# A change to a kernel

A Trainium2 kernel in Tile for eight cores. Each change is traced through the code before it is run; then its result is given, and at the end why.

## The inputs

From the reference program:

~~~python
kernel_name = 'mk_macaron_d1_jaxref_r8_3621d6'
_drawn_inputs = setup_float32
def setup_float32(seed: int=0):
    np.random.seed(seed)
    _w = jnp.asarray
    def _L0_attn_setup():
        import jax, jax.numpy as jnp
        import numpy as np
        B, N, DE, H, DH = (2, 128, 128, 16, 64)
        DK = H * DH
        MIN_EXP = -30.0
        EPS = 0.0001
        key = jax.random.key(0)
        ks = jax.random.split(key, 8)
        def g(i, shape, sc=1.0):
            return jax.random.normal(ks[i], shape, jnp.float32) * sc
        freqs = 10000.0 ** (-np.arange(DH // 2, dtype=np.float64) / (DH // 2))
        omega = jnp.asarray(np.tile(freqs[None, :], (H, 1)), jnp.float32)
        return {'x': g(0, (B, N, DE)), 'Wq': g(1, (DE, 2 * DK), 1.0 / np.sqrt(DE)), 'Wk': g(2, (DE, 2 * DK), 1.0 / np.sqrt(DE)), 'Wv': g(3, (DE, 2 * DK), 1.0 / np.sqrt(DE)), 'Wo': g(4, (2 * DK, DE), 1.0 / np.sqrt(2 * DK)), 'omega': omega, 'mu_raw': g(5, (H,)) - 2.0, 'sigma_raw': g(6, (H,)), 'eta_raw': jnp.ones((H,), jnp.float32), 'gamma_raw': jnp.ones((H,), jnp.float32), 'tau': jnp.ones((H,), jnp.float32), 'nu_raw': jnp.ones((H,), jnp.float32) * 4.0}
    _L0_attn_in = _L0_attn_setup()
    def _L0_ffn_setup():
        import jax, jax.numpy as jnp
        import numpy as np
        B, S, D = (4, 256, 128)
        E, K = (8, 2)
        H = 176
        key = jax.random.key(0)
        kx, kr, k1, k2, k3 = jax.random.split(key, 5)
        s = 0.02
        return {'x': jax.random.normal(kx, (B, S, D), dtype=jnp.float32), 'w_router': jax.random.normal(kr, (E, D), dtype=jnp.float32) * s, 'w1': jax.random.normal(k1, (E, D, H), dtype=jnp.float32) * s, 'w2': jax.random.normal(k2, (E, H, D), dtype=jnp.float32) * s, 'w3': jax.random.normal(k3, (E, D, H), dtype=jnp.float32) * s}
    _L0_ffn_in = _L0_ffn_setup()
    _d = {'L0_attn_x': _L0_attn_in['x'], 'L0_attn_Wq': _L0_attn_in['Wq'], 'L0_attn_Wk': _L0_attn_in['Wk'], 'L0_attn_Wv': _L0_attn_in['Wv'], 'L0_attn_Wo': _L0_attn_in['Wo'], 'L0_attn_omega': _L0_attn_in['omega'], 'L0_attn_mu_raw': _L0_attn_in['mu_raw'], 'L0_attn_sigma_raw': _L0_attn_in['sigma_raw'], 'L0_attn_eta_raw': _L0_attn_in['eta_raw'], 'L0_attn_gamma_raw': _L0_attn_in['gamma_raw'], 'L0_attn_tau': _L0_attn_in['tau'], 'L0_attn_nu_raw': _L0_attn_in['nu_raw'], 'L0_ffn_w_router': _L0_ffn_in['w_router'], 'L0_ffn_w1': _L0_ffn_in['w1'], 'L0_ffn_w2': _L0_ffn_in['w2'], 'L0_ffn_w3': _L0_ffn_in['w3']}
    _x0 = _d['L0_attn_x']
    _d['L0_attn_x'] = jax.random.normal(jax.random.fold_in(jax.random.key(0), 1), (8, 512, 128), dtype=_x0.dtype)
    del _x0
    return _d
def setup_float32(seed=0):
    import zlib
    import numpy as np
    out = dict(_drawn_inputs(seed))
    spreads = {'L0_attn_eta_raw': (1.0, 0.6),
     'L0_attn_gamma_raw': (1.0, 0.6),
     'L0_attn_tau': (1.0, 0.2),
     'L0_attn_nu_raw': (4.0, 0.6)}
    factors = {'L0_ffn_w_router': 8.0, 'L0_ffn_w1': 8.0, 'L0_ffn_w2': 8.0, 'L0_ffn_w3': 8.0}
    for name, (base, spread) in spreads.items():
        noise = np.random.default_rng([zlib.crc32(name.encode()), seed]).standard_normal(out[name].shape)
        drawn = base * np.exp(spread * noise) if base else spread * noise
        out[name] = jnp.asarray(drawn.astype(out[name].dtype))
    for name, factor in factors.items():
        out[name] = (out[name] * factor).astype(out[name].dtype)
    return out
def setup_inputs():
    return {k: jnp.asarray(v).astype(jnp.bfloat16) for k, v in setup_float32(0).items()}
~~~

## The kernel

This version passes the check below. Lines that stand in the diff are not repeated here, as marked.

~~~python
import math
import concourse.bass as bass
import concourse.tile as tile
from concourse import mybir
A = mybir.ActivationFunctionType
O = mybir.AluOpType
F32, BF, F32R, I32 = mybir.dt.float32, mybir.dt.bfloat16, mybir.dt.float32r, mybir.dt.int32
GROUPS = [list(range(8))]
C8 = ("core_a", "core_b", "hbm")
NG = 4
MAGIC = 12582912.0
TWO_PI = 2.0 * math.pi
PI_HI = 6.28125
PI_LO = TWO_PI - PI_HI
def input_shard_spec():
    spec = {"L0_attn_x": (None, C8, None), "L0_attn_omega": (C8, None)}
    for n in ("mu_raw", "sigma_raw", "eta_raw", "gamma_raw", "tau", "nu_raw"):
        spec["L0_attn_" + n] = (C8,)
    return spec
def kernel(tc, ins, outs):
    nc = tc.nc
    V, S, P, T = nc.vector, nc.scalar, nc.gpsimd, nc.tensor
# ... lines 23 to 32 stand in the diff
        pm = es.enter_context(tc.tile_pool(name="pm", bufs=2, space=bass.MemoryType.PSUM))
        py = es.enter_context(tc.tile_pool(name="py", bufs=1, space=bass.MemoryType.PSUM))
        def mmt(shape, dtype=F32, name="mm"):
            return pm.tile(shape, dtype, name=name, tag="mm")
        xb = cst.tile([128, NG, 128], BF, name="xb")
        xflat = x[:, :, :].rearrange("(g b) f d -> (b f) g d", g=NG)
        for g in range(NG):
# ... lines 40 to 51 stand in the diff
        w1 = cst.tile([128, 8, 176], BF, name="w1")
# ... lines 53 to 59 stand in the diff
        wkk = cst.tile([128, 2, 128], BF, name="wkk")
        wv = cst.tile([128, 2, 128], BF, name="wv")
        wo = cst.tile([128, 2, 128], BF, name="wo")
        for t, n in ((wq, "Wq"), (wkk, "Wk"), (wv, "Wv")):
            nc.sync.dma_start(out=t[:], in_=ins["L0_attn_" + n][:, :].rearrange("d (c k) -> d c k", c=2)[:, :, bass.ds(pid * 128, 128)])
        nc.sync.dma_start(out=wo[:], in_=ins["L0_attn_Wo"][:, :].rearrange("(c k) d -> k c d", c=2)[bass.ds(pid * 128, 128), :, :])
        identf = cst.tile([128, 128], F32, name="identf")
        identb = cst.tile([128, 128], BF, name="identb")
        P.memset(identf[:], 0.0)
        P.affine_select(out=identf[:], in_=identf[:], pattern=[[-1, 128]], compare_op=O.not_equal, fill=1.0, base=0, channel_multiplier=1)
        V.tensor_copy(identb[:], identf[:])
        mask = cst.tile([128, 128], F32, name="mask")
        P.memset(mask[:], 0.0)
        P.affine_select(out=mask[:], in_=mask[:], pattern=[[-1, 128]], compare_op=O.is_ge, fill=-1e20, base=0, channel_multiplier=1)
        sel = cst.tile([128, 2, 2], BF, name="sel")
        V.memset(sel[:], 0.0)
# ... lines 76 to 91 stand in the diff
        S.activation(em[:], pf[:, 0, :], A.Exp, scale=-1.0)
        V.tensor_scalar(em[:], em[:], 1.0, None, O.add)
        mu = cst.tile([128, 2], F32, name="mu")
        V.reciprocal(mu[:], em[:])
        V.tensor_scalar(mu[:], mu[:], 1e-4, None, O.add)
        sp = cst.tile([128, 4, 2], F32, name="sp")
        ab = cst.tile([128, 4, 2], F32, name="ab")
        S.activation(ab[:], pf[:, 1:5, :], A.Abs)
        S.activation(ab[:], ab[:], A.Exp, scale=-1.0)
        S.activation(ab[:], ab[:], A.Ln, bias=1.0)
        V.scalar_tensor_tensor(out=sp[:], in0=pf[:, 1:5, :], scalar=0.0, in1=ab[:], op0=O.max, op1=O.add)
        rmu = cst.tile([128, 2], F32, name="rmu")
        V.reciprocal(rmu[:], mu[:])
        nA = cst.tile([128, 2], F32, name="nA")
        V.scalar_tensor_tensor(out=nA[:], in0=sp[:, 0, :], scalar=-0.5, in1=rmu[:], op0=O.mult, op1=O.mult)
        AB = cst.tile([128, 2], F32, name="AB")
        V.tensor_tensor(out=AB[:], in0=sp[:, 1, :], in1=sp[:, 2, :], op=O.add)
        V.tensor_tensor(out=AB[:], in0=AB[:], in1=nA[:], op=O.subtract)
        nlnu = cst.tile([128, 2], F32, name="nlnu")
        S.activation(nlnu[:], sp[:, 3, :], A.Ln)
        V.tensor_scalar(nlnu[:], nlnu[:], -1.0, None, O.mult)
        coef = cst.tile([128, 2], F32, name="coef")
        V.tensor_scalar(coef[:], sp[:, 3, :], 64.0, -0.5, O.add, O.mult)
        V.tensor_tensor(out=coef[:], in0=coef[:], in1=pf[:, 5, :], op=O.mult)
        cz = cst.tile([128, 2], F32, name="cz")
        V.tensor_scalar(cz[:], coef[:], 0.0, -1e-12, O.is_equal, O.mult)
        V.tensor_tensor(out=coef[:], in0=coef[:], in1=cz[:], op=O.add)
        rc = cst.tile([128, 2], F32, name="rc")
        V.reciprocal(rc[:], coef[:])
        rc32 = cst.tile([128, 2], F32, name="rc32")
        V.tensor_scalar(rc32[:], rc[:], -32.0, None, O.mult)
        nmu = cst.tile([128, 2], F32, name="nmu")
        V.tensor_scalar(nmu[:], mu[:], -1.0, None, O.mult)
# ... lines 125 to 134 stand in the diff
            e2 = wk1.tile([128, 512], F32, name="e2")
            S.activation(e2[:], cl[:, 0, :], A.Exp, scale=2.0)
            lv = wk1.tile([128, 512], F32, name="lv")
            S.activation(lv[:], e2[:], A.Ln, scale=nA[:, hs], bias=AB[:, hs])
# ... lines 139 to 254 stand in the diff
                for j, (w, scl) in enumerate(((wq, 1.0), (wkk, -2.0))):
                    p1 = mmt([128, 512])
                    T.matmul(p1[:], w[:, c, :], xt)
                    S.activation(QK[:, c, j, :], p1[:], A.Copy, scale=scl)
            Vp = wk.tile([128, 4, 256], BF, name="Vp")
            for half in range(2):
                p1 = mmt([128, 512])
                for k in range(2):
                    J = 2 * half + k
                    T.matmul(p1[:, 256 * k : 256 * k + 256], xt[:, 128 * J : 128 * J + 128], M[:])
# ... lines 265 to 270 stand in the diff
                    for c in range(2):
# ... lines 272 to 277 stand in the diff
                    P.tensor_tensor(
                        out=DG[:, h, j, :, :],
                        in0=identf[:].unsqueeze(1).to_broadcast([128, 4, 128]),
# ... lines 281 to 350 stand in the diff
~~~

## The check

Each version is built for the chip and then run in the instruction-level simulator with its race detector on. The run must end, and the outputs must be finite and agree with the reference within bounds. A version can fail by a data race, a semaphore race, a deadlock, NaN or inf, wrong values, a read of memory that it has not written, or a refusal by the build. The simulator fills memory that was never written with NaN and refuses most reads of bytes that still belong to an earlier tile. Tile gives a tile its slot at its first write; tiles of one tag take their slots in the order in which the code first writes them, while other ready work may be reordered; a deadlock over slots is found when the kernel is built.

## Change 1, to the kernel above

~~~diff
--- before.py
+++ after.py
@@ -23,10 +23,13 @@
     out = outs[0]
     x = ins["L0_attn_x"]
     from contextlib import ExitStack
+    ACT = mybir.EngineType.Activation
     with ExitStack() as es:
+        es.enter_context(tc.manual_schedule(engines={ACT}))
         cst = es.enter_context(tc.tile_pool(name="cst", bufs=1))
         wk = es.enter_context(tc.tile_pool(name="wk", bufs=2))
         wk1 = es.enter_context(tc.tile_pool(name="wk1", bufs=1))
+        fw = es.enter_context(tc.tile_pool(name="fw", bufs=1))
         wk3 = es.enter_context(tc.tile_pool(name="wk3", bufs=3))
         px = es.enter_context(tc.tile_pool(name="px", bufs=3, space=bass.MemoryType.PSUM))
         pt = es.enter_context(tc.tile_pool(name="pt", bufs=2, space=bass.MemoryType.PSUM))
@@ -40,12 +43,12 @@
             nc.sync.dma_start(out=xb[:, g, :], in_=x[2 * g : 2 * g + 2, :, :].rearrange("b f d -> (b f) d"))
         prm = cst.tile([128, 6, 2], BF, name="prm")
         for k, n in enumerate(("mu_raw", "sigma_raw", "eta_raw", "gamma_raw", "nu_raw", "tau")):
-            nc.scalar.dma_start(out=prm[:, k, :], in_=ins["L0_attn_" + n][:].unsqueeze(0).to_broadcast([128, 2]))
+            nc.sync.dma_start(out=prm[:, k, :], in_=ins["L0_attn_" + n][:].unsqueeze(0).to_broadcast([128, 2]))
         omb = cst.tile([128, 1], BF, name="omb")
         om_d = ins["L0_attn_omega"]
         for h in range(2):
             for s in range(2):
-                nc.scalar.dma_start(out=omb[64 * h + 32 * s : 64 * h + 32 * s + 32, 0:1], in_=om_d[h, :].unsqueeze(1))
+                nc.sync.dma_start(out=omb[64 * h + 32 * s : 64 * h + 32 * s + 32, 0:1], in_=om_d[h, :].unsqueeze(1))
         wrT_b = cst.tile([128, 8], BF, name="wrT_b")
         wr_b = cst.tile([8, 128], BF, name="wr_b")
         nc.sync.dma_start(out=wr_b[:], in_=ins["L0_ffn_w_router"][:, :])
@@ -53,7 +56,7 @@
         w3 = cst.tile([128, 8, 176], BF, name="w3")
         w2 = cst.tile([128, 11, 128], BF, name="w2")
         nc.sync.dma_start(out=w1[:], in_=ins["L0_ffn_w1"][:, :, :].rearrange("e d h -> d e h"))
-        nc.scalar.dma_start(out=w3[:], in_=ins["L0_ffn_w3"][:, :, :].rearrange("e d h -> d e h"))
+        nc.sync.dma_start(out=w3[:], in_=ins["L0_ffn_w3"][:, :, :].rearrange("e d h -> d e h"))
         nc.sync.dma_start(out=w2[:], in_=ins["L0_ffn_w2"][:, :, :].rearrange("e h d -> (e h) d").rearrange("(c p) d -> p c d", p=128))
         pid = nc.sync.partition_id()
         wq = cst.tile([128, 2, 128], BF, name="wq")
@@ -76,16 +79,140 @@
         for h in range(2):
             V.memset(sel[64 * h : 64 * h + 64, 0, h : h + 1], 1.0)
             V.memset(sel[64 * h : 64 * h + 64, 1, h : h + 1], 0.25)
-        io = cst.tile([128, 3, 512], I32, name="io")
+        io = wk.tile([128, 3, 512], I32, name="io", tag="DG")
         P.iota(io[:, 0, :], pattern=[[-1, 512]], base=384, channel_multiplier=1)
         P.iota(io[:, 1, :], pattern=[[1, 512]], base=0, channel_multiplier=-1)
         P.iota(io[:, 2, :], pattern=[[1, 512]], base=0, channel_multiplier=0)
-        dtf = cst.tile([128, 3, 512], F32, name="dtf")
-        S.activation(dtf[:], io[:], A.Abs)
+        dtf = wk.tile([128, 3, 512], F32, name="dtf", tag="DG")
         ps = mmt([128, 8], BF)
         T.transpose(ps[:], wr_b[:], identb[0:8, 0:8])
         wrT = cst.tile([128, 8], F32, name="wrT")
         V.tensor_copy(wrT[:], ps[:])
+        eps = cst.tile([128, 1], F32, name="eps")
+        V.memset(eps[:], 1e-5)
+        mhalf = cst.tile([128, 1], F32, name="mhalf")
+        V.memset(mhalf[:], -0.5)
+        ebase = cst.tile([128, 8], F32, name="ebase")
+        V.memset(ebase[:], math.e)
+        def layernorm(src, dst):
+            st = wk.tile([128, 6], F32, name="ln_st")
+            mv = wk.tile([128, 2], F32, name="ln_mv")
+            V.bn_stats(out=st[:], in_=src)
+            V.bn_aggr(out=mv[:], in_=st[:])
+            rs = wk.tile([128, 1], F32, name="ln_rs")
+            V.tensor_scalar(rs[:], mv[:, 1:2], 1e-5, None, O.add)
+            P.tensor_tensor(out=rs[:], in0=rs[:], in1=mhalf[:], op=O.pow)
+            V.tensor_scalar(dst, src, mv[:, 0:1], rs[:], O.subtract, O.mult)
+        def ffn_route(src, xdt, pool_exp, tag):
+            xn = wk.tile([128, 128], F32, name="f_xn")
+            layernorm(src, xn[:])
+            pT = mmt([128, 128])
+            T.transpose(pT[:], xn[:], identf[:])
+            xTf = wk.tile([128, 128], F32, name="f_xTf")
+            xTb = fw.tile([128, 128], xdt, name="f_xTb" + tag)
+            V.tensor_copy(xTf[:], pT[:])
+            V.tensor_copy(xTb[:], pT[:])
+            pl = mmt([128, 8])
+            T.matmul(pl[:], xTf[:], wrT[:])
+            lg = wk.tile([128, 8], F32, name="f_lg")
+            V.tensor_copy(lg[:], pl[:])
+            top = wk.tile([128, 8], F32, name="f_top")
+            V.max(top[:], lg[:])
+            ex = wk.tile([128, 8], F32, name="f_ex")
+            sm = wk.tile([128, 1], F32, name="f_sm")
+            if pool_exp:
+                df = wk.tile([128, 8], F32, name="f_df")
+                V.tensor_scalar(df[:], lg[:], top[:, 0:1], None, O.subtract)
+                P.tensor_tensor(out=ex[:], in0=ebase[:], in1=df[:], op=O.pow)
+                V.reduce_sum(out=sm[:], in_=ex[:], axis=mybir.AxisListType.X)
+            else:
+                nm = wk.tile([128, 1], F32, name="f_nm")
+                V.tensor_scalar(nm[:], top[:, 0:1], -1.0, None, O.mult)
+                S.activation(ex[:], lg[:], A.Exp, bias=nm[:], accum_out=sm[:])
+            V.reciprocal(sm[:], sm[:])
+            gt = fw.tile([128, 8], F32, name="f_gt" + tag)
+            V.scalar_tensor_tensor(out=gt[:], in0=lg[:], scalar=top[:, 1:2], in1=ex[:], op0=O.is_ge, op1=O.mult)
+            V.tensor_scalar(gt[:], gt[:], sm[:], 0.5, O.mult, O.mult)
+            return xTb, gt
+        def ffn_experts(src, xTb, gt, wa, wb, dst):
+            hg = wk.tile([128, 1408], BF, name="f_hg")
+            for c in range(4):
+                pg = mmt([128, 352])
+                T.matmul(pg[:], xTb[:], wa[:, 2 * c : 2 * c + 2, :].rearrange("p e h -> p (e h)"))
+                sg = wk.tile([128, 352], F32, name="f_sg")
+                S.activation(sg[:], pg[:], A.Silu)
+                pu = mmt([128, 352])
+                T.matmul(pu[:], xTb[:], wb[:, 2 * c : 2 * c + 2, :].rearrange("p e h -> p (e h)"))
+                for e in range(2):
+                    V.scalar_tensor_tensor(
+                        out=hg[:, 352 * c + 176 * e : 352 * c + 176 * e + 176],
+                        in0=pu[:, 176 * e : 176 * e + 176],
+                        scalar=gt[:, 2 * c + e : 2 * c + e + 1],
+                        in1=sg[:, 176 * e : 176 * e + 176],
+                        op0=O.mult,
+                        op1=O.mult,
+                    )
+            hT = wk.tile([128, 11, 128], BF, name="f_hT")
+            for lo, hi in ((0, 8), (8, 11)):
+                ph = mmt([128, 128 * (hi - lo)], BF)
+                for c in range(lo, hi):
+                    T.transpose(ph[:, 128 * (c - lo) : 128 * (c - lo) + 128], hg[:, 128 * c : 128 * c + 128], identb[:])
+                V.tensor_copy(hT[:, lo:hi, :].rearrange("p c t -> p (c t)"), ph[:])
+            po = mmt([128, 128])
+            for c in range(11):
+                T.matmul(po[:], hT[:, c, :], w2[:, c, :], start=(c == 0), stop=(c == 10))
+            V.tensor_tensor(out=dst, in0=po[:], in1=src, op=O.add)
+        def exchange(dst, src, **pat):
+            with tc.collective(replica_groups=GROUPS, shared_outs=[dst], sems=1) as cc:
+                inc = cc.remote_dma_broadcast_einops(dst, src, remote_sem=cc.sems[0], **pat)
+                cc.wait_inc(cc.sems[0], inc, acquire=[dst])
+        w1r = cst.tile([128, 8, 176], F32R, name="w1r")
+        w3r = cst.tile([128, 8, 176], F32R, name="w3r")
+        S.copy(w1r[:], w1[:])
+        S.copy(w3r[:], w3[:])
+        x1 = cst.tile([128, NG, 128], F32, name="x1")
+        xT = [cst.tile([128, 2, 8, 64], BF, name=f"xT{g}") for g in range(NG)]
+        S.preload_act_table_set("natural_log_exp_and_others")
+        routed = [ffn_route(xb[:, g, :], F32R, False, str(g)) for g in range(NG)]
+        S.preload_act_table_set("silu_and_others")
+        for g in range(NG):
+            ffn_experts(xb[:, g, :], *routed[g], w1r, w3r, x1[:, g, :])
+            xn = wk.tile([128, 128], BF, name="a_xn")
+            layernorm(x1[:, g, :], xn[:])
+            pT = mmt([128, 128], BF)
+            T.transpose(pT[:], xn[:], identb[:])
+            mine = wk.tile([128, 2, 64], BF, name="a_mine")
+            V.tensor_copy(mine[:].rearrange("p b f -> p (b f)"), pT[:])
+            exchange(xT[g][:], mine[:], repeat="R p b f -> S p b R f")
+        S.activation(dtf[:], io[:], A.Abs)
+        M = cst.tile([128, 256], BF, name="M")
+        psv = mmt([128, 256], BF)
+        for c in range(2):
+            T.transpose(psv[:, 128 * c : 128 * c + 128], wv[:, c, :], identb[:])
+        wvT = cst.tile([128, 2, 128], BF, name="wvT")
+        V.tensor_copy(wvT[:].rearrange("p c d -> p (c d)"), psv[:])
+        psM = [mmt([128, 128]) for _ in range(2)]
+        for h in range(2):
+            r = slice(64 * h, 64 * h + 64)
+            for c in range(2):
+                T.matmul(psM[h][:], wvT[r, c, :], wo[r, c, :], start=(c == 0), stop=(c == 1))
+            V.tensor_copy(M[:, 128 * h : 128 * h + 128], psM[h][:])
+        om = cst.tile([128, 1], F32, name="om")
+        V.tensor_copy(om[:], omb[:])
+        for h in range(2):
+            V.tensor_scalar(om[64 * h + 32 : 64 * h + 64, :], om[64 * h + 32 : 64 * h + 64, :], -1.0, None, O.mult)
+        CS = cst.tile([128, 2, 512], BF, name="CS")
+        ang = wk1.tile([128, 2, 512], F32, name="ang", tag="M1")
+        rn = wk1.tile([128, 2, 512], F32, name="rn", tag="M2")
+        V.tensor_scalar(ang[:, 1, :], dtf[:, 2, :], om[:], None, O.mult)
+        V.tensor_scalar(ang[:, 0, :], dtf[:, 2, :], om[:], math.pi / 2, O.mult, O.add)
+        V.tensor_scalar(rn[:], ang[:], 1.0 / TWO_PI, MAGIC, O.mult, O.add)
+        V.tensor_scalar(rn[:], rn[:], -MAGIC, None, O.add)
+        V.scalar_tensor_tensor(out=ang[:], in0=rn[:], scalar=-PI_HI, in1=ang[:], op0=O.mult, op1=O.add)
+        V.scalar_tensor_tensor(out=ang[:], in0=rn[:], scalar=-PI_LO, in1=ang[:], op0=O.mult, op1=O.add)
+        V.tensor_scalar(ang[:], ang[:], 3.1415925, -3.1415925, O.min, O.max)
+        S.activation(CS[:], ang[:], A.Sin)
+        S.preload_act_table_set("natural_log_exp_and_others")
         pf = cst.tile([128, 6, 2], F32, name="pf")
         V.tensor_copy(pf[:], prm[:])
         em = cst.tile([128, 2], F32, name="em")
@@ -125,10 +252,11 @@
         EK = cst.tile([128, 2, 512], F32R, name="EK")
         EI = cst.tile([128, 2, 512], F32R, name="EI")
         RT = cst.tile([128, 2, 512], F32, name="RT")
+        RA = cst.tile([128, 2, 512], F32, name="RA")
         TT = cst.tile([128, 2, 512], F32, name="TT")
         for h in range(2):
             hs = slice(h, h + 1)
-            cl = wk1.tile([128, 2, 512], F32, name="cl")
+            cl = wk1.tile([128, 2, 512], F32, name="cl", tag="SQ")
             V.tensor_scalar(cl[:], dtf[:, 0:2, :], nmu[:, hs], -30.0, O.mult, O.max)
             S.activation(EK[:, h, :], cl[:, 1, :], A.Exp)
             S.activation(EI[:, h, :], cl[:, 0, :], A.Exp, scale=-1.0)
@@ -139,116 +267,12 @@
             V.tensor_tensor(out=e2[:], in0=cl[:, 0, :], in1=lv[:], op=O.subtract)
             S.activation(RT[:, h, :], e2[:], A.Exp, bias=nlnu[:, hs])
             V.tensor_scalar(TT[:, h, :], lv[:], rc32[:, hs], None, O.mult)
+            V.tensor_copy(RA[:, h, 0:128], RT[:, h, 384:512])
+            V.tensor_copy(RA[:, h, 128:512], RT[:, h, 128:512])
             V.scalar_tensor_tensor(out=TT[:, h, 384:512], in0=mask[:], scalar=rc[:, hs], in1=TT[:, h, 384:512], op0=O.mult, op1=O.add)
-        om = cst.tile([128, 1], F32, name="om")
-        V.tensor_copy(om[:], omb[:])
-        for h in range(2):
-            V.tensor_scalar(om[64 * h + 32 : 64 * h + 64, :], om[64 * h + 32 : 64 * h + 64, :], -1.0, None, O.mult)
-        CS = cst.tile([128, 2, 512], BF, name="CS")
-        ang = cst.tile([128, 2, 512], F32, name="ang")
-        rn = cst.tile([128, 2, 512], F32, name="rn")
-        V.tensor_scalar(ang[:, 1, :], dtf[:, 2, :], om[:], None, O.mult)
-        V.tensor_scalar(ang[:, 0, :], dtf[:, 2, :], om[:], math.pi / 2, O.mult, O.add)
-        V.tensor_scalar(rn[:], ang[:], 1.0 / TWO_PI, MAGIC, O.mult, O.add)
-        V.tensor_scalar(rn[:], rn[:], -MAGIC, None, O.add)
-        V.scalar_tensor_tensor(out=ang[:], in0=rn[:], scalar=-PI_HI, in1=ang[:], op0=O.mult, op1=O.add)
-        V.scalar_tensor_tensor(out=ang[:], in0=rn[:], scalar=-PI_LO, in1=ang[:], op0=O.mult, op1=O.add)
-        V.tensor_scalar(ang[:], ang[:], 3.1415925, -3.1415925, O.min, O.max)
-        S.activation(CS[:], ang[:], A.Sin)
-        M = cst.tile([128, 256], BF, name="M")
-        psv = mmt([128, 256], BF)
-        for c in range(2):
-            T.transpose(psv[:, 128 * c : 128 * c + 128], wv[:, c, :], identb[:])
-        wvT = cst.tile([128, 2, 128], BF, name="wvT")
-        V.tensor_copy(wvT[:].rearrange("p c d -> p (c d)"), psv[:])
-        psM = [mmt([128, 128]) for _ in range(2)]
-        for h in range(2):
-            r = slice(64 * h, 64 * h + 64)
-            for c in range(2):
-                T.matmul(psM[h][:], wvT[r, c, :], wo[r, c, :], start=(c == 0), stop=(c == 1))
-            V.tensor_copy(M[:, 128 * h : 128 * h + 128], psM[h][:])
-        eps = cst.tile([128, 1], F32, name="eps")
-        V.memset(eps[:], 1e-5)
-        mhalf = cst.tile([128, 1], F32, name="mhalf")
-        V.memset(mhalf[:], -0.5)
-        def layernorm(src, dst):
-            st = wk.tile([128, 6], F32, name="ln_st")
-            mv = wk.tile([128, 2], F32, name="ln_mv")
-            V.bn_stats(out=st[:], in_=src)
-            V.bn_aggr(out=mv[:], in_=st[:])
-            rs = wk.tile([128, 1], F32, name="ln_rs")
-            V.tensor_scalar(rs[:], mv[:, 1:2], 1e-5, None, O.add)
-            P.tensor_tensor(out=rs[:], in0=rs[:], in1=mhalf[:], op=O.pow)
-            V.tensor_scalar(dst, src, mv[:, 0:1], rs[:], O.subtract, O.mult)
-        def ffn(src, dst):
-            xn = wk.tile([128, 128], F32, name="f_xn")
-            layernorm(src, xn[:])
-            pT = mmt([128, 128])
-            T.transpose(pT[:], xn[:], identf[:])
-            xTf = wk.tile([128, 128], F32, name="f_xTf")
-            xTb = wk.tile([128, 128], BF, name="f_xTb")
-            S.copy(xTf[:], pT[:])
-            V.tensor_copy(xTb[:], pT[:])
-            pl = mmt([128, 8])
-            T.matmul(pl[:], xTf[:], wrT[:])
-            lg = wk.tile([128, 8], F32, name="f_lg")
-            V.tensor_copy(lg[:], pl[:])
-            top = wk.tile([128, 8], F32, name="f_top")
-            V.max(top[:], lg[:])
-            nm = wk.tile([128, 1], F32, name="f_nm")
-            V.tensor_scalar(nm[:], top[:, 0:1], -1.0, None, O.mult)
-            ex = wk.tile([128, 8], F32, name="f_ex")
-            sm = wk.tile([128, 1], F32, name="f_sm")
-            S.activation(ex[:], lg[:], A.Exp, bias=nm[:], accum_out=sm[:])
-            V.reciprocal(sm[:], sm[:])
-            gt = wk.tile([128, 8], F32, name="f_gt")
-            V.scalar_tensor_tensor(out=gt[:], in0=lg[:], scalar=top[:, 1:2], in1=ex[:], op0=O.is_ge, op1=O.mult)
-            V.tensor_scalar(gt[:], gt[:], sm[:], 0.5, O.mult, O.mult)
-            hg = wk.tile([128, 1408], BF, name="f_hg")
-            for c in range(4):
-                pg = mmt([128, 352])
-                T.matmul(pg[:], xTb[:], w1[:, 2 * c : 2 * c + 2, :].rearrange("p e h -> p (e h)"))
-                sg = wk.tile([128, 352], BF, name="f_sg")
-                S.activation(sg[:], pg[:], A.Silu)
-                pu = mmt([128, 352])
-                T.matmul(pu[:], xTb[:], w3[:, 2 * c : 2 * c + 2, :].rearrange("p e h -> p (e h)"))
-                for e in range(2):
-                    V.scalar_tensor_tensor(
-                        out=hg[:, 352 * c + 176 * e : 352 * c + 176 * e + 176],
-                        in0=pu[:, 176 * e : 176 * e + 176],
-                        scalar=gt[:, 2 * c + e : 2 * c + e + 1],
-                        in1=sg[:, 176 * e : 176 * e + 176],
-                        op0=O.mult,
-                        op1=O.mult,
-                    )
-            hT = wk.tile([128, 11, 128], BF, name="f_hT")
-            for lo, hi in ((0, 8), (8, 11)):
-                ph = mmt([128, 128 * (hi - lo)], BF)
-                for c in range(lo, hi):
-                    T.transpose(ph[:, 128 * (c - lo) : 128 * (c - lo) + 128], hg[:, 128 * c : 128 * c + 128], identb[:])
-                V.tensor_copy(hT[:, lo:hi, :].rearrange("p c t -> p (c t)"), ph[:])
-            po = mmt([128, 128])
-            for c in range(11):
-                T.matmul(po[:], hT[:, c, :], w2[:, c, :], start=(c == 0), stop=(c == 10))
-            V.tensor_tensor(out=dst, in0=po[:], in1=src, op=O.add)
-        def exchange(dst, src, **pat):
-            with tc.collective(replica_groups=GROUPS, shared_outs=[dst], sems=1) as cc:
-                inc = cc.remote_dma_broadcast_einops(dst, src, remote_sem=cc.sems[0], **pat)
-                cc.wait_inc(cc.sems[0], inc, acquire=[dst])
-        x1 = cst.tile([128, NG, 128], F32, name="x1")
-        xT = [cst.tile([128, 2, 8, 64], BF, name=f"xT{g}") for g in range(NG)]
-        for g in range(NG):
-            xf = wk.tile([128, 128], F32, name="xf")
-            V.tensor_copy(xf[:], xb[:, g, :])
-            ffn(xf[:], x1[:, g, :])
-            xn = wk.tile([128, 128], BF, name="a_xn")
-            layernorm(x1[:, g, :], xn[:])
-            pT = mmt([128, 128], BF)
-            T.transpose(pT[:], xn[:], identb[:])
-            mine = wk.tile([128, 2, 64], BF, name="a_mine")
-            V.tensor_copy(mine[:].rearrange("p b f -> p (b f)"), pT[:])
-            exchange(xT[g][:], mine[:], repeat="R p b f -> S p b R f")
-        def attention(b, ysrc):
+        prepped = {}
+        OFF = [0, 1024, 128, 512]
+        def prep_a(b):
             xt = xT[b // 2][:, b % 2, :, :].rearrange("p r f -> p (r f)")
             QK = wk.tile([128, 2, 2, 512], BF, name="QK")
             for c in range(2):
@@ -265,6 +289,9 @@
                 S.copy(Vp[:, 2 * half : 2 * half + 2, :].rearrange("p j m -> p (j m)"), p1[:])
             SQ = wk1.tile([128, 2, 2, 512], BF, name="SQ")
             P.tensor_tensor(out=SQ[:], in0=QK[:], in1=QK[:], op=O.mult)
+            prepped[b] = [QK, Vp, SQ]
+        def prep_b(b):
+            QK, Vp, SQ = prepped[b]
             pn = mmt([128, 2, 4, 2])
             for j in range(2):
                 for I in range(4):
@@ -272,6 +299,14 @@
                         T.matmul(pn[:, j, I, :], SQ[:, c, j, 128 * I : 128 * I + 128], sel[:, j, :], start=(c == 0), stop=(c == 1))
             nrm = wk.tile([128, 2, 4, 2], F32, name="nrm")
             V.tensor_copy(nrm[:], pn[:])
+            M1 = wk1.tile([128, 2, 2, 512], BF, name="M1")
+            M2 = wk1.tile([128, 2, 2, 512], BF, name="M2")
+            RO = wk.tile([128, 2, 2, 512], BF, name="RO")
+            f4 = "p c j t -> p (c j) t"
+            V.tensor_tensor(out=M1[:].rearrange(f4), in0=QK[:].rearrange(f4), in1=CS[:, 0, :].unsqueeze(1).to_broadcast([128, 4, 512]), op=O.mult)
+            V.tensor_tensor(out=M2[:].rearrange(f4), in0=QK[:].rearrange(f4), in1=CS[:, 1, :].unsqueeze(1).to_broadcast([128, 4, 512]), op=O.mult)
+            V.tensor_tensor(out=RO[:, 0], in0=M1[:, 0], in1=M2[:, 1], op=O.subtract)
+            V.tensor_tensor(out=RO[:, 1], in0=M1[:, 1], in1=M2[:, 0], op=O.add)
             DG = wk.tile([128, 2, 2, 4, 128], F32R, name="DG")
             for h in range(2):
                 for j in range(2):
@@ -281,70 +316,116 @@
                         in1=nrm[:, j, :, h].unsqueeze(2).to_broadcast([128, 4, 128]),
                         op=O.mult,
                     )
-            M1 = wk1.tile([128, 2, 2, 512], BF, name="M1")
-            M2 = wk1.tile([128, 2, 2, 512], BF, name="M2")
-            RO = wk.tile([128, 2, 2, 512], BF, name="RO")
-            f4 = "p c j t -> p (c j) t"
-            V.tensor_tensor(out=M1[:].rearrange(f4), in0=QK[:].rearrange(f4), in1=CS[:, 0, :].unsqueeze(1).to_broadcast([128, 4, 512]), op=O.mult)
-            V.tensor_tensor(out=M2[:].rearrange(f4), in0=QK[:].rearrange(f4), in1=CS[:, 1, :].unsqueeze(1).to_broadcast([128, 4, 512]), op=O.mult)
-            V.tensor_tensor(out=RO[:, 0], in0=M1[:, 0], in1=M2[:, 1], op=O.subtract)
-            V.tensor_tensor(out=RO[:, 1], in0=M1[:, 1], in1=M2[:, 0], op=O.add)
-            yp = py.tile([128, 512], F32, name="yp")
-            for h in range(2):
-                hp = slice(64 * h, 64 * h + 64)
-                off = [0, 128, 384, 768]
-                L = wk.tile([128, 1280], F32, name="L")
-                banks = [px.tile([128, 512], F32, name="xp", tag="xp") for _ in range(3)]
-                place = [(0, 0), (0, 128), (1, 0), (2, 0)]
-                for I in range(4):
+            prepped[b] = (RO, Vp, DG)
+        st = {}
+        ysrc = [cst.tile([128, 2, 8, 64], BF, name=f"ysrc{g}") for g in range(NG)]
+        yrcv = [cst.tile([128, 8, 2, 64], BF, name=f"yrcv{g}") for g in range(NG)]
+        def scores(u):
+            b, h = divmod(u, 2)
+            RO, Vp, DG = prepped[b]
+            hp = slice(64 * h, 64 * h + 64)
+            L = wk.tile([128, 1280], F32, name="L")
+            for rows, o0 in (((0, 2), 0), ((3,), 512), ((1,), 1024)):
+                bk = px.tile([128, 512], F32, name="xp", tag="xp")
+                w = 0
+                for I in rows:
                     n = 128 * (I + 1)
-                    bk, o = place[I]
-                    X = banks[bk][:, o : o + n]
+                    X = bk[:, w : w + n]
+                    w += n
                     T.matmul(X, DG[:, h, 0, I, :], EI[:, h, 512 - n : 512], start=True, stop=False, skip_group_check=True)
                     for c in range(2):
                         T.matmul(X, RO[hp, c, 0, 128 * I : 128 * I + 128], RO[hp, c, 1, 0:n], start=False, stop=False, skip_group_check=True)
                     for J in range(I + 1):
                         d = I - J
                         T.matmul(X[:, 128 * J : 128 * J + 128], EK[:, h, 128 * d : 128 * d + 128], DG[:, h, 1, J, :], start=False, stop=(J == I), skip_group_check=True)
-                    V.scalar_tensor_tensor(out=L[:, off[I] : off[I] + n], in0=X, scalar=0.0, in1=RT[:, h, 512 - n : 512], op0=O.max, op1=O.mult)
-                S.activation(L[:], L[:], A.Ln, bias=1.0)
-                mx = wk.tile([128, 4], F32, name="mx")
-                G = wk.tile([128, 1280], F32, name="G")
-                for I in range(4):
-                    n = 128 * (I + 1)
-                    V.tensor_tensor_reduce(out=G[:, off[I] : off[I] + n], in0=L[:, off[I] : off[I] + n], in1=TT[:, h, 512 - n : 512], scale=coef[:, h : h + 1], scalar=-3.0e38, op0=O.add, op1=O.max, accum_out=mx[:, I : I + 1])
-                V.tensor_scalar(mx[:], mx[:], -1.0, None, O.mult)
-                Pb = wk.tile([128, 1280], BF, name="Pb")
-                sm = wk.tile([128, 4], F32, name="sm")
-                for I in range(4):
-                    n = 128 * (I + 1)
-                    S.activation(Pb[:, off[I] : off[I] + n], G[:, off[I] : off[I] + n], A.Exp, bias=mx[:, I : I + 1], accum_out=sm[:, I : I + 1])
-                V.reciprocal(sm[:], sm[:])
-                DR = wk.tile([128, 4, 128], BF, name="DR")
-                P.tensor_tensor(out=DR[:], in0=identf[:].unsqueeze(1).to_broadcast([128, 4, 128]), in1=sm[:].unsqueeze(2).to_broadcast([128, 4, 128]), op=O.mult)
-                for J in range(4):
-                    n = 512 - 128 * J
-                    pp = pt.tile([128, 512], F32, name="pp", tag="pp")
+                tab = RA[:, h, :] if len(rows) == 2 else RT[:, h, 512 - w : 512]
+                V.scalar_tensor_tensor(out=L[:, o0 : o0 + w], in0=bk[:, 0:w], scalar=0.0, in1=tab, op0=O.max, op1=O.mult)
+            st[u] = L
+        def logs(u):
+            S.activation(st[u][:], st[u][:], A.Ln, bias=1.0)
+        def soft(u):
+            b, h = divmod(u, 2)
+            L = st[u]
+            mx = wk.tile([128, 4], F32, name="mx")
+            G = wk.tile([128, 1280], F32, name="G")
+            for I in (3, 2, 1, 0):
+                n = 128 * (I + 1)
+                sl = slice(OFF[I], OFF[I] + n)
+                V.tensor_tensor_reduce(out=G[:, sl], in0=L[:, sl], in1=TT[:, h, 512 - n : 512], scale=coef[:, h : h + 1], scalar=-3.0e38, op0=O.add, op1=O.max, accum_out=mx[:, I : I + 1])
+            V.tensor_scalar(mx[:], mx[:], -1.0, None, O.mult)
+            Pb = wk.tile([128, 1280], BF, name="Pb")
+            sm = wk.tile([128, 4], F32, name="sm")
+            for I in (3, 2, 1, 0):
+                n = 128 * (I + 1)
+                sl = slice(OFF[I], OFF[I] + n)
+                S.activation(Pb[:, sl], G[:, sl], A.Exp, bias=mx[:, I : I + 1], accum_out=sm[:, I : I + 1])
+            V.reciprocal(sm[:], sm[:])
+            DR = wk.tile([128, 4, 128], BF, name="DR")
+            P.tensor_tensor(out=DR[:], in0=identf[:].unsqueeze(1).to_broadcast([128, 4, 128]), in1=sm[:].unsqueeze(2).to_broadcast([128, 4, 128]), op=O.mult)
+            st[u] = (Pb, DR)
+        yps = {}
+        def values(u):
+            b, h = divmod(u, 2)
+            Vp = prepped[b][1]
+            Pb, DR = st.pop(u)
+            if h == 0:
+                yps[b] = py.tile([128, 512], F32, name="yp")
+            yp = yps[b]
+            PTs = {}
+            for Js in ((0,), (1, 3), (2,)):
+                pp = pt.tile([128, 512], F32, name="pp", tag="pp")
+                PT = wk3.tile([128, 512], BF, name="PT")
+                w = 0
+                for J in Js:
+                    PTs[J] = PT[:, w : w + 512 - 128 * J]
                     for I in range(J, 4):
-                        T.matmul(pp[:, 128 * (I - J) : 128 * (I - J) + 128], Pb[:, off[I] + 128 * J : off[I] + 128 * J + 128], DR[:, I, :])
-                    PT = wk3.tile([128, 512], BF, name="PT")
-                    S.copy(PT[:, 0:n], pp[:, 0:n])
-                    T.matmul(yp[:, 128 * J : 512], Vp[:, J, 128 * h : 128 * h + 128], PT[:, 0:n], start=(h == 0 and J == 0), stop=(h == 1 and J == 3), skip_group_check=True)
-            V.tensor_copy(ysrc, yp[:])
-        for g in range(NG):
-            ysrc = cst.tile([128, 2, 8, 64], BF, name=f"ysrc{g}")
-            yrcv = cst.tile([128, 8, 2, 64], BF, name=f"yrcv{g}")
-            for bb in range(2):
-                attention(2 * g + bb, ysrc[:, bb, :, :].rearrange("p r f -> p (r f)"))
-            exchange(yrcv[:], ysrc[:], rearrange="R p b S f -> S p R b f")
+                        T.matmul(pp[:, w : w + 128], Pb[:, OFF[I] + 128 * J : OFF[I] + 128 * J + 128], DR[:, I, :])
+                        w += 128
+                S.copy(PT[:, 0:w], pp[:, 0:w])
+                for J in Js:
+                    T.matmul(yp[:, 128 * J : 512], Vp[:, J, 128 * h : 128 * h + 128], PTs[J], start=(h == 0 and J == 0), stop=(h == 1 and J == 2), skip_group_check=True)
+            if h == 1:
+                g, bb = divmod(b, 2)
+                V.tensor_copy(ysrc[g][:, bb, :, :].rearrange("p r f -> p (r f)"), yp[:])
+                if bb == 1:
+                    exchange(yrcv[g][:], ysrc[g][:], rearrange="R p b S f -> S p R b f")
+        x2 = cst.tile([128, NG, 128], F32, name="x2")
+        routed2 = {}
+        def second_route(g):
             pr = mmt([128, 128])
             for r in range(8):
-                T.matmul(pr[:], yrcv[:, r].rearrange("p b f -> p (b f)"), identb[:], start=(r == 0), stop=(r == 7))
-            x2 = wk.tile([128, 128], F32, name="x2")
-            V.tensor_tensor(out=x2[:], in0=pr[:], in1=x1[:, g, :], op=O.add)
+                T.matmul(pr[:], yrcv[g][:, r].rearrange("p b f -> p (b f)"), identb[:], start=(r == 0), stop=(r == 7))
+            V.tensor_tensor(out=x2[:, g, :], in0=pr[:], in1=x1[:, g, :], op=O.add)
+            routed2[g] = ffn_route(x2[:, g, :], BF, True, str(g))
+        def second_experts(g):
             ob = wk.tile([128, 128], BF, name="ob")
-            ffn(x2[:], ob[:])
+            ffn_experts(x2[:, g, :], *routed2[g], w1, w3, ob[:])
             og = cst.tile([128, 8, 128], BF, name=f"og{g}")
             exchange(og[:], ob[:], repeat="R p f -> S p R f")
             for bb in range(2):
                 nc.sync.dma_start(out=out[2 * g + bb, :, :].rearrange("(r f) d -> f r d", f=64), in_=og[64 * bb : 64 * bb + 64, :, :])
+        NU = 16
+        prep_a(0)
+        prep_b(0)
+        for u in range(NU + 2):
+            if u < NU:
+                scores(u)
+            if u >= 2:
+                values(u - 2)
+            if u < NU:
+                logs(u)
+            if 1 <= u <= NU:
+                soft(u - 1)
+            nb = u // 2 + 1
+            if nb < 8:
+                if u % 2 == 0:
+                    prep_a(nb)
+                else:
+                    prep_b(nb)
+            if u >= 6 and u % 4 == 3 and u < NU + 1:
+                second_route((u - 7) // 4)
+        S.preload_act_table_set("silu_and_others")
+        for g in range(3):
+            second_experts(g)
+        second_route(3)
+        second_experts(3)
~~~

### Trace

1. The hunks in order, with what each touches:
 - Head: `manual_schedule(engines={ACT})`, so ACT keeps the code's order. New pool `fw`, bufs=1.
 - DMAs of `prm`, `omb` and `w3` move from the ACT queue to SP.
 - Setup: `io` and `dtf` move to `wk` tag `DG`. The FFN is split into `ffn_route` and `ffn_experts`, with `w1r`/`w3r` in F32R. The first FFN now precedes the tables. `ang` and `rn` take `wk1` tags `M1` and `M2`. Act-table preloads are added.
 - Tables: new `RA`; `cl` takes tag `SQ`.
 - Attention: split into `prep_a`, `prep_b`, `scores`, `logs`, `soft`, `values`. Touched are, among others, `QK`, `Vp`, `SQ`, `RO`, `DG`, `L`, `G`, `Pb`, `DR`, `PT`, `xp`, `pp`, `yp`.
 - Tail: a pipelined loop over 16 units, with the second FFN spread through it and after it.

2. Do the routed tiles outlive a one-slot pool? Four pairs from `ffn_route` are alive together, named `"f_xTb" + tag` and `"f_gt" + tag` with tags "0" to "3". Distinct names give distinct slots, as the passing code's four simultaneously live `xT{g}` in bufs=1 `cst` must have. The second generation of `f_xTb0` is written in `second_route(0)`, after `ffn_experts` for g=0 has read the first. That is clear.

3. Do the shared table tags fit? `io` and `dtf` are 6144 bytes each in a tag sized by `DG` (2·2·4·128·4 = 8192). Slots: `io` 0, `dtf` 1, DG(0) 0, DG(1) 1. `io` is last read by the `Abs` activation, `dtf` by the `cl` computation, both earlier in the code than any `DG` write. `ang`, `rn` and `cl` are 4096 bytes, equal to `M1`, `M2` and `SQ` (2·2·512·2), and each finishes before `prep_a(0)`. These hold.

4. Does the repacking of score columns agree with its offsets? `OFF = [0, 1024, 128, 512]`. Rows (0,2) fill 128+384 = 512 columns at o0=0, row 3 fills 512 at 512, row 1 fills 256 at 1024; total 1280. `RA` columns 0:128 copy RT 384:512, which row 0 needs (512-n with n=128), and 128:512 copy RT 128:512, which row 2 needs. In one bank row 2's `start=True` comes after row 0's chain has ended. The Trainium skill's PSUM page says that a start clears bits and not data, so row 0's sums stay. The offsets agree.

5. Is the `yp` accumulation intact? J order is 0, 1, 3, 2; the start at h=0, J=0 writes all 512 columns; the stop sits on J=2 at h=1, which is issued last. `Js=(1,3)` uses 384+128 = 512 columns of `pp`. `yp` has one slot, taken in `values(2b)` and last read in `values(2b+1)`, with nothing of the tag between. That is sound.

6. Are new operands legal? The `pow` for `ex` on GpSimd has only SBUF operands, `ebase` and `df`. `xTb` and `w1r` are both F32R in the first FFN, and both BF with `w1` in the second. `ebase`, `mhalf` and `identb` are written before use. ACT, which can write SBUF, writes `w1r`. Nothing printed is refused here.

7. Space: about 20 KiB of `cst` (`io`, `dtf`, `ang`, `rn`) and a separate `cl` go away; `w1r`/`w3r` add 11264 bytes, `RA` 4096, `fw` about 2.2 KiB, wider `f_sg` 1408. There is no net growth to pursue.

8. Which two-slot `wk` tiles span the pipeline? `L(u)` is written in `scores(u)` and last read in `soft(u)` in trip u+1, before `scores(u+2)`. `Pb(u)` is written in trip u+1 and read by `values(u)` in trip u+2, before the next but one. `RO(b)` and `DG(b)` are written in trip 2b-1 and last read by `scores(2b+1)` in trip 2b+1, before `prep_b(b+1)` there. `QK(b)` ends in `prep_b(b)`. Two slots are enough for each.

9. `Vp` remains: `Vp = wk.tile([128, 4, 256], BF, name="Vp")`, pool bufs=2, written in `prep_a` by `S.copy(Vp[:, 2 * half : 2 * half + 2, :]...`, read in `values` through `prepped[b][1]`. Is it released in time? By trip:
 - before the loop: `prep_a(0)` writes Vp(0), slot 0.
 - u=0: nb=1, `prep_a(1)` writes Vp(1), slot 1.
 - u=1: `prep_b(1)`; no values.
 - u=2: `scores(2)`, `values(0)` (b=0, h=0, reads Vp(0)), `logs(2)`, `soft(1)`, then nb=2, `prep_a(2)` writes Vp(2).
 - u=3: `scores(3)`, `values(1)`: divmod(1,2) = (0,1), reads Vp(0) columns 128:256.
 So at the end of trip 2 three `Vp` tiles are needed: Vp(0) for `values(1)`, Vp(1) for `values(2)` and `values(3)`, and the new Vp(2). Only two slots exist.

10. Could the scheduler run `values(1)` before the copy into Vp(2)? The matmul that reads Vp(0) takes `PTs[J]`, which is filled by `S.copy(PT[:, 0:w], pp[:, 0:w])` on ACT. In the code those copies stand in trip 3, after the Vp(2) copy of trip 2, and ACT is in the `manual_schedule` set, so they stay behind it. The cycle is: ACT's Vp(2) copy waits for slot 0; slot 0 waits for the `yp` matmuls of `values(1)`; these wait for the `PT` copies; the copies wait behind the Vp(2) copy on ACT. No other writer of Vp exists to break it.

11. Does the same demand recur? For a middle case b=2, Vp(4) comes in trip 6 while `values(5)` in trip 7 still reads Vp(2). At the end, Vp(7) comes in trip 12 while `values(11)` in trip 13 needs Vp(5). The first instance already stops the schedule. In the old code `attention(b)` finished with `Vp` before the next call, so two slots sufficed there.

12. Weighing: the other checks closed, and the `Vp` cycle does not depend on timing, since ACT order and slot count are fixed by the printed lines. It would be met when slots are assigned at build, before any value is computed. The forecast is a deadlock over the `Vp` slots.

Verdict before the run: it deadlocks (chance of passing: 4 in 100).

### Result

The version deadlocked.

~~~text
concourse.bass_interp.DeadlockException: Deadlock detected!
Tile Vp_1018 (needed by I-1022, InstTensorCopy from kernel.py::289) is waiting for a slot of tag 'Vp' (without tag= or offset=, a tile's tag is its name) of pool 'wk' (bufs=2); all of that tag's slots are held by Vp_762, Vp_847.
Tile pp_1075 (needed by I-1077, InstMatmult from kernel.py::382) is waiting for a slot of tag 'pp' (without tag= or offset=, a tile's tag is its name) of pool 'pt' (bufs=2); all of that tag's slots are held by pp_1058, pp_1066.
Tile mm_1099 (needed by I-1100, InstMatmult from kernel.py::299) is waiting for a slot of tag 'mm' (without tag= or offset=, a tile's tag is its name) of pool 'pm' (bufs=2); all of that tag's slots are held by mm_1019, mm_1023.
If the tiles on a line above must be live at the same time, raise bufs= for their tag or give some of them another tag.
Core 0, ins I-1026, InstTensorCopy from kernel.py::289 deadlocked waiting for instruction I-1022, InstTensorCopy from kernel.py::289 to start in instruction I-1026
Core 0, ins I-1064, InstTensorCopy from kernel.py::384 deadlocked waiting for instruction I-1026, InstTensorCopy from kernel.py::289 to start in instruction I-1064
Core 0, ins I-1065, InstMatmult from kernel.py::386 deadlocked waiting for instruction I-1064, InstTensorCopy from kernel.py::384 to complete in instruction I-1065
Core 0, ins I-1072, InstTensorCopy from kernel.py::384 deadlocked waiting for instruction I-1064, InstTensorCopy from kernel.py::384 to start in instruction I-1072
Core 0, ins I-1073, InstMatmult from kernel.py::386 deadlocked waiting for instruction I-1072, InstTensorCopy from kernel.py::384 to complete in instruction I-1073
Core 0, ins I-1073, InstMatmult from kernel.py::386 deadlocked waiting for instruction I-1065, InstMatmult from kernel.py::386 to start in instruction I-1073
[cut]
~~~

## Trying a fix

Steps 9 and 10 found this fault. `Vp_1018` is the Vp(2) of those steps and `Vp_762`, `Vp_847` are Vp(0) and Vp(1); I-1022 and I-1026 are its copies, and I-1064 is a `PT` copy behind them. The repair must supply a third slot, which pool `wk3` has.

~~~diff
--- before.py
+++ after.py
@@ -281,5 +281,5 @@
                     T.matmul(p1[:], w[:, c, :], xt)
                     S.activation(QK[:, c, j, :], p1[:], A.Copy, scale=scl)
-            Vp = wk.tile([128, 4, 256], BF, name="Vp")
+            Vp = wk3.tile([128, 4, 256], BF, name="Vp")
             for half in range(2):
                 p1 = mmt([128, 512])
~~~

Vp(b) is last read in trip 2b+3, and Vp(b+3) is first written in trip 2b+4, so three slots suffice throughout. The `pp` and `mm` waits should clear with it. The tag grows from 4096 to 6144 bytes per partition; the printed tiles sum to under 195 KiB of about 208 KiB. The remaining risk is a fault in values or races that the deadlock hid; the trace found none. Chance of passing: 86 in 100.

The patched version passed the check.

The run confirms that a third slot lets the schedule finish with the ACT order kept and with outputs within bounds; the patched version was not run on a chip. The patch cures the fault for the check. It gives up 2048 bytes per partition and takes back no part of the change. The printed code shows no other tile that needs a slot more. A third slot is not the only possible repair, as the text before the run has it: by the same count, two slots would do if the copies into `Vp(b+2)` stood after `values(2b+1)` in the code. That order was not tried.

## Why change 1 failed

The rule, from the code and the message: a tag's slot frees only after the tile's last reader, and that reader must not depend on work that `manual_schedule(engines={ACT})` holds behind the copy waiting for the slot. Before the change `attention(b)` issued every reader of its `Vp` before the next call wrote one, so two slots were enough.

On a chip. The build stops while the instructions are being ordered, so no program exists and nothing reaches a chip.

The trace in hindsight. The forecast was right. Step 9 decided it by counting three live `Vp` tiles against two slots, and step 10 by closing the cycle through the fixed ACT order. Both hold.

The passing run of the patched version, which differs only in the pool of `Vp`, settles for the simulator the doubts closed in steps 2 to 8, among them the shared tags, the repacked score columns, the `yp` order, the operands and the space.

To carry over. When a loop is software-pipelined and an engine is held to code order, count for each tile the later generations written before its last reader in code order. If that count reaches `bufs`, check whether the last reader depends on work that the held engine keeps behind the write that waits for the slot.
